# A change to a kernel

A Trainium2 kernel in Tile. Each change is traced through the code before it is run; then its result is given, and at the end why.

## The kernel

This version passes the check below. Lines that stand in the diff are not repeated here, as marked.

~~~python
import math
from collections import deque
from contextlib import ExitStack
import concourse.bass as bass
import concourse.tile as tile
from concourse import mybir
from concourse.masks import make_identity
from concourse._compat import with_exitstack
F32 = mybir.dt.float32
BF16 = mybir.dt.bfloat16
AF = mybir.ActivationFunctionType
ALU = mybir.AluOpType
AX = mybir.AxisListType
PSUM = bass.MemoryType.PSUM
P = 128
NB = 512
EPS = 1e-6
N_HEADS = 16
@with_exitstack
def tile_cond_transformer_block(
    ctx: ExitStack,
    tc: tile.TileContext,
    x: bass.AP,
    cond_t: bass.AP,
# ... lines 25 to 31 stand in the diff
):
    nc = tc.nc
    NBLK, _, C, _ = x.shape
    B = cond_t.shape[1]
    D = C * P
    NF = gh_w.shape[0]
    QB = NBLK // B
    L = QB * NB
    KT = L // P
    DH = D // N_HEADS
    HG = P // DH
    FG = 4
    HQ = 256
# ... lines 45 to 57 stand in the diff
    make_identity(nc, ident_bf)
    ones_mean = const.tile([P, P], F32, tag="ones_mean", name="ones_mean")
    nc.vector.memset(ones_mean, 1.0 / D)
    ones_sum = const.tile([P, DH], F32, tag="ones_sum", name="ones_sum")
    nc.vector.memset(ones_sum, 1.0)
    eps = const.tile([P, 1], F32, tag="eps", name="eps")
    nc.vector.memset(eps, EPS)
    NP = 3 * HG
    split = [const.tile([P, QT, P], BF16, tag=f"split{i}", name=f"split{i}") for i in range(2)]
    for t in split:
        nc.vector.memset(t, 0.0)
    pick = const.tile([NP, HG], F32, tag="pick", name="pick")
    nc.vector.tensor_reduce(pick, ident[:NP, :NP].rearrange("p (h i) -> p h i", i=3), AX.X, ALU.add)
    select = const.tile([NP, HG, P], BF16, tag="select", name="select")
    nc.vector.tensor_copy(select, pick.unsqueeze(2).to_broadcast([NP, HG, P]))
    mod = const.tile([P, 4 * C, B], F32, tag="mod", name="mod")
    condT = const.tile([P, B], F32, tag="condT", name="condT")
    modb = sb.tile([P, 4 * C], F32, tag="shift", name="modb")
    modw = sb.tile([P, 4 * D], F32, tag="b", name="modw", bufs=2)
    nc.scalar.dma_start(out=condT, in_=cond_t)
    nc.scalar.dma_start(out=modb, in_=mod_b)
# ... lines 79 to 84 stand in the diff
        for k in range(0, P, n):
            nc.tensor.matmul(dst[k : k + n, :], w[:, k : k + n], moving, start=start, stop=stop)
# ... lines 87 to 95 stand in the diff
            state[tag] = sb.tile([P, NB], F32, tag="tot", name=f"tot{tag}", bufs=1)
            nc.vector.tensor_tensor(state[tag], sq[0], sq[1], ALU.add)
        else:
            for t in sq:
                nc.vector.tensor_tensor(state[tag], state[tag], t, ALU.add)
    def norm_root(tag: str):
        pm = ps.tile([P, NB], F32, tag="w", name=f"pm{tag}")
        mm(pm, ones_mean, state.pop(tag), True, True)
        inv = sb.tile([P, NB], F32, tag="inv", name=f"inv{tag}", bufs=1)
        nc.scalar.activation(inv, pm, AF.Sqrt, bias=eps)
        state[tag] = inv
    def compact(tag: str, t, rows: int, n: int):
        inv_s[tag] = tc.dram_tile([P // rows, n], F32, name=f"sums{tag}")
        nc.scalar.dma_start(out=inv_s[tag], in_=t[0:P:rows, :])
    def take(tag: str):
        src = inv_s.pop(tag)
        few = sb.tile([P, src.shape[0] * src.shape[1] // P], F32, tag="few", name=f"few{tag}", bufs=2)
        nc.scalar.dma_start(out=few, in_=src.rearrange("h (p c) -> (h p) c", c=few.shape[1]))
        state["few", tag] = few
    def invert(tag: str):
        few = state["few", tag]
        nc.vector.reciprocal(few, few)
    def put(tag: str):
        few = state.pop(("few", tag))
        inv_s[tag] = tc.dram_tile(list(few.shape), F32, name=f"invs{tag}")
        nc.scalar.dma_start(out=inv_s[tag], in_=few)
    def spread_inverse(tag: str, t, rows: int, n: int):
        src = inv_s.pop(tag).rearrange("(h p) c -> h (p c)", p=rows)
        for h in range(P // rows):
            nc.scalar.dma_start(
                out=t[h * rows : (h + 1) * rows, :], in_=src[h : h + 1, :].to_broadcast([rows, n])
            )
    def norm_compact(tag: str):
        compact(tag, state[tag], P, NB)
    def norm_spread(tag: str):
        spread_inverse(tag, state[tag], P, NB)
    def norm_scale(dst, tag: str, c: int):
        nc.vector.tensor_tensor(dst[:, c, :], dst[:, c, :], state[tag], ALU.mult)
    def norm_mod(which: int, b: int, dst, c: int):
        nc.scalar.activation(
            dst[:, c, :],
            dst[:, c, :],
            AF.Identity,
            bias=mod[:, (2 * which + 1) * C + c, b : b + 1],
            scale=mod[:, 2 * which * C + c, b : b + 1],
        )
# ... lines 142 to 148 stand in the diff
        nc.scalar.activation(inv, pm, AF.Sqrt, bias=eps)
        nc.vector.reciprocal(inv, inv)
        state[tag] = inv
    def norm_rest(which: int, b: int, dst, tag: str):
        for c in range(C):
            norm_scale(dst, tag, c)
            norm_mod(which, b, dst, c)
    def load_modw(which: int):
        cols = slice(which * 2 * D, (which + 1) * 2 * D)
        nc.sync.dma_start(out=modw[:, cols], in_=mod_w[:, cols])
    def load_y(b: int, half: int):
        t = sb.tile([P, C, NB], F32, tag="a", name=f"y{b}_{half}", bufs=3)
        for c in range(0, C, 1 if b == 0 else C):
            to = slice(c, c + 1 if b == 0 else C)
# ... lines 163 to 173 stand in the diff
            if (b, hg) == (0, 0) and (which, half) != (1, 1):
                at = which * L + half * NB
                t = kq[0][:, at : at + NB]
            else:
                t = sb.tile([P, NB], F32, tag="st", name=f"st{b}_{hg}_{which}_{half}", bufs=2)
            nc.scalar.activation(t, pp, AF.Copy, scale=SCALE if which else 1.0)
            nc.sync.dma_start(out=kq_s[b, hg][:, which, half * NB : (half + 1) * NB], in_=t)
# ... lines 181 to 187 stand in the diff
            t = sb.tile([P, NB], F32, tag="st", name=f"sv{b}_{kt}", bufs=2)
            nc.scalar.copy(t, pp)
            nc.sync.dma_start(out=v_s[b][:, :, kt, :], in_=t.rearrange("p (a c) -> p a c", a=C))
        return evict
    def load_kq(m: int):
        n, hg = divmod(m, C)
        b, qb = divmod(n, QB)
        t = sb.tile([P, L + NB], F32, tag="kq", name=f"kq{m}", bufs=2)
        nc.sync.dma_start(out=t[:, :L], in_=kq_s[b, hg][:, 0, :])
        nc.sync.dma_start(out=t[:, L:], in_=kq_s[b, hg][:, 1, qb * NB : (qb + 1) * NB])
        kq[m] = t
    def load_v(m: int):
        n, hg = divmod(m, C)
        t = sb.tile([P, KT, P], F32, tag="v", name=f"v{m}", bufs=2)
        nc.sync.dma_start(out=t, in_=v_s[n // QB][:, hg, :, :])
        v[m] = t
    def scores(r: int):
        j, u = divmod(r, UN)
        m, qh = divmod(j, NB // HQ)
        t = kq[m]
        sc = ps_sc.tile([P, HG, 2, HQ], F32, tag="sc", name=f"sc{r}")
        q0 = L + qh * HQ
        for k in range(2):
            kt = 2 * u + k
            for i in range(HG):
                rows = slice(i * DH, (i + 1) * DH)
# ... lines 214 to 240 stand in the diff
        nc.vector.tensor_reduce(top, state.pop(("mt", j)), AX.X, ALU.max)
        to = split[j % 2][:, :, :NP].rearrange("p a (h i) -> p a h i", i=3)
        nc.vector.tensor_scalar_mul(to[:, :, :, 0], top, -1.0)
        nc.vector.tensor_tensor(top, top, to[:, :, :, 0], ALU.add)
        nc.vector.tensor_scalar_mul(to[:, :, :, 1], top, -1.0)
        nc.vector.scalar_tensor_tensor(to[:, :, :, 2], top, -1.0, to[:, :, :, 1], ALU.mult, ALU.subtract)
    def parts_T(j: int):
        pt = ps.tile([P, HQ // P, P], BF16, tag="w", name=f"pt{j}")
        for qt in range(HQ // P):
# ... lines 250 to 267 stand in the diff
    def weighted(r: int):
        j, u = divmod(r, UN)
        m = j // (NB // HQ)
        if u == 0:
            av[j] = ps_av.tile([P, HQ], F32, tag="av", name=f"av{j}")
        for k in range(2):
            kt = 2 * u + k
            for i in range(HG):
# ... lines 276 to 282 stand in the diff
    def accumulate(r: int):
        j, u = divmod(r, UN)
        if u == 0:
# ... lines 286 to 298 stand in the diff
    def sums(j: int):
# ... lines 300 to 306 stand in the diff
        nc.scalar.copy(t, state.pop(("sum", j)))
        compact(f"s{j}", t, DH, HQ)
    def sums_in(j: int):
        t = sb.tile([P, HQ], F32, tag="rec", name=f"rec{j}", bufs=2)
        spread_inverse(f"s{j}", t, DH, HQ)
        state["rec", j] = t
    def inverse(j: int):
        rec = sb.tile([P, HQ], F32, tag="rec", name=f"rec{j}", bufs=2)
        nc.vector.reciprocal(rec, state.pop(("sum", j)))
        state["rec", j] = rec
    def normalize(j: int):
        m, qh = divmod(j, NB // HQ)
        n, hg = divmod(m, C)
        rec = state.pop(("rec", j))
        if qh == 0:
            oT[n, hg] = sb.tile([P, NB], F32, tag=f"oT{hg}", name=f"oT{m}")
        nc.vector.tensor_tensor(oT[n, hg][:, qh * HQ : (qh + 1) * HQ], avs.pop(j), rec, ALU.mult)
# ... lines 324 to 345 stand in the diff
                nc.vector.tensor_tensor(res[n][:, d, :], res[n][:, d, :], x2[n][:, d, :], ALU.add)
        return evict
    def add_res(n: int):
        nc.gpsimd.dma_start(
            out=res[n].rearrange("p c q -> p (c q)"),
# ... lines 351 to 387 stand in the diff
    pinned = {}
    first = deque()
    queue = deque()
    halfway = {}
    ended = {}
    def pin(g, fn, *a):
        pinned.setdefault(g, []).append((fn, a))
    def between(g, fn, *a):
        halfway.setdefault(g, []).append((fn, a))
    def after(g, fn, *a):
        ended.setdefault(g, []).append((fn, a))
    def chains_of(b: int, half: int):
        todo = []
        for hg in range(C):
            todo.append(((load_wkq, (hg,)), project_kq, (b, hg, 0, half)))
            todo.append((None, project_kq, (b, hg, 1, half)))
        for kt in range(half * KT // 2, (half + 1) * KT // 2):
            todo.append((None, project_v, (b, kt)))
        return todo
    def enqueue(g: int, load, fn, a):
        queue.append((g, load, fn, a))
    for kt in range(KT // 2, KT):
        enqueue(0, None, project_v, (0, kt))
    for hg in range(1, C):
        enqueue(0, (load_wkq, (hg,)), project_kq, (0, hg, 0, 0))
        enqueue(0, None, project_kq, (0, hg, 0, 1))
        enqueue(0, None, project_kq, (0, hg, 1, 0))
    for hg in range(C):
        enqueue(0, (load_wkq, (hg,)), project_kq, (0, hg, 1, 1))
# ... lines 417 to 423 stand in the diff
            for k in range(2):
                after(s - 8 + k, lambda b=b, half=half, tag=tag, k=k: norm_squares(y[b, half], tag, k))
            between(s - 6, norm_root, tag)
            after(s - 5, lambda tag=tag: nc.vector.reciprocal(state[tag], state[tag]))
            for c in range(C):
                between(s - 4, lambda b=b, half=half, tag=tag, c=c: norm_scale(y[b, half], tag, c))
# ... lines 430 to 467 stand in the diff
        pin(m * MS + 4, load_v, m)
    loads = deque(load for _, load, _, _ in queue if load is not None)
    def fetch():
# ... lines 471 to 479 stand in the diff
            fetch()
        return fn(*a)
    with tc.manual_schedule(
        engines={mybir.EngineType.PE, mybir.EngineType.DVE, mybir.EngineType.Activation, mybir.EngineType.Pool}
    ):
        load_y(0, 0)
        load_modw(0)
# ... lines 487 to 493 stand in the diff
        def modulation(k: int):
            pm = ps.tile([P, 4 * C, B], F32, tag="w", name=f"pmod{k}")
            cols = slice(k * 2 * C, (k + 1) * 2 * C)
            for i in range(k * 2 * C, (k + 1) * 2 * C):
                nc.tensor.matmul(pm[:, i, :], modw[:, i * P : (i + 1) * P], condT, start=True, stop=True)
            nc.vector.tensor_tensor(
                mod[:, cols, :], pm[:, cols, :], modb[:, cols].unsqueeze(2).to_broadcast([P, 2 * C, B]), ALU.add
            )
        modulation(0)
        norm_rest(0, 0, y[0, 0], "a0_0")
        kq[0] = sb.tile([P, L + NB], F32, tag="kq", name="kq0", bufs=2)
        evicts = [project_kq(0, 0, which, 0) for which in range(2)]
        norm_sum(y[0, 1], "a0_1")
        for evict in evicts:
            evict()
        norm_rest(0, 0, y[0, 1], "a0_1")
        for kt in range(KT // 2):
            project_v(0, kt)()
            if kt == 0:
                modulation(1)
        project_kq(0, 0, 0, 1)()
        direct = NR // UN - 2
# ... lines 516 to 522 stand in the diff
            j_m = g // UN - 1
            m_on = 0 <= j_m < NR // UN
            j_s = g // UN - 2
# ... lines 526 to 549 stand in the diff
                take(f"s{j_n}")
            if kind == 3 and n_on and j_n < direct:
# ... lines 552 to 599 stand in the diff
                invert(f"s{j_n}")
# ... lines 601 to 631 stand in the diff
    from concourse.bass_utils import run_bass_kernel_spmd
    given = {k.removeprefix("L0_cond_"): np.asarray(a) for k, a in inputs.items()}
    x = given["x"]
    B, L, D = x.shape
    C = D // P
    NF = given["gate_w"].shape[0] // P
    NBLK = B * L // NB
    norms = ("g1", "b1", "g2", "b2")
    def inputs_first(w):
        return w.reshape(-1, P, C, P).transpose(0, 3, 2, 1)
    arrays = {
        "x": x.reshape(NBLK, NB, C, P).transpose(0, 3, 2, 1),
        "cond_t": given["cond_256"].T,
# ... lines 645 to 653 stand in the diff
    args = [
        nc.dram_tensor(k, a.shape, mybir.dt.from_np(a.dtype), kind="ExternalInput").ap() for k, a in arrays.items()
    ]
    args.append(nc.dram_tensor("out", arrays["in_x"].shape, F32, kind="ExternalOutput").ap())
    with tile.TileContext(nc) as tc:
        tile_cond_transformer_block(tc, *args)
    got = run_bass_kernel_spmd(nc, [arrays], core_ids=[0]).results[0]["out"]
    return got.transpose(0, 3, 2, 1).reshape(B, L, D)
~~~

## The check

Each version is built for the chip and then run in the instruction-level simulator with its race detector on. The run must end, and the outputs must be finite and agree with the reference within bounds. A version can fail by a data race, a semaphore race, a deadlock, NaN or inf, wrong values, a read of memory that it has not written, or a refusal by the build. The simulator fills memory that was never written with NaN and refuses most reads of bytes that still belong to an earlier tile. Tile gives a tile its slot at its first write; tiles of one tag take their slots in the order in which the code first writes them, while other ready work may be reordered; a deadlock over slots is found when the kernel is built.

## Change 1, to the kernel above

~~~diff
--- before.py
+++ after.py
@@ -25,7 +25,8 @@
     mod_w: bass.AP,
     mod_b: bass.AP,
     kq_w: bass.AP,
-    vo_w: bass.AP,
+    v_w: bass.AP,
+    o_w: bass.AP,
     gh_w: bass.AP,
     out_w: bass.AP,
     out: bass.AP,
@@ -45,13 +46,14 @@
     QT = HQ // P
     UN = KT // 2
     RAW = 9
-    PACE = 1.6
+    PACE = 1.5
     SCALE = 1.0 / math.sqrt(DH)
     const = ctx.enter_context(tc.tile_pool(name="const", bufs=1))
     sb = ctx.enter_context(tc.tile_pool(name="sb", bufs=1))
     ps_sc = ctx.enter_context(tc.tile_pool(name="ps_sc", bufs=1, space=PSUM))
     ps_av = ctx.enter_context(tc.tile_pool(name="ps_av", bufs=1, space=PSUM))
-    ps = ctx.enter_context(tc.tile_pool(name="ps", bufs=3, space=PSUM))
+    ps = ctx.enter_context(tc.tile_pool(name="ps", bufs=2, space=PSUM))
+    ps_b = ctx.enter_context(tc.tile_pool(name="ps_b", bufs=1, space=PSUM))
     ident = const.tile([P, P], F32, tag="ident", name="ident")
     make_identity(nc, ident)
     ident_bf = const.tile([P, P], BF16, tag="ident_bf", name="ident_bf")
@@ -79,6 +81,7 @@
     kq_s = {(b, hg): tc.dram_tile([P, 2, L], F32, name=f"kqs{b}_{hg}") for b in range(B) for hg in range(C)}
     v_s = [tc.dram_tile([P, C, KT, P], F32, name=f"vs{b}") for b in range(B)]
     inv_s = {}
+    s_w = [tc.dram_tile([P, 4, 2, P], F32, name=f"sw{f}") for f in range(NF)]
     columns = [P]
     def mm(dst, w, moving, start: bool, stop: bool):
         n = columns[0]
@@ -87,9 +90,16 @@
     y, wkq, wv, wo, kq, v = {}, {}, {}, {}, {}, {}
     raw, rmax, shift, mT, av, acc, avs, oT = {}, {}, {}, {}, {}, {}, {}, {}
     x2, res, h, fw, ow = {}, {}, {}, {}, {}
+    bank_a, bank_b, fifth = {}, {}, {}
     state = {}
+    turn = [1]
+    def bank(name: str):
+        turn[0] += 1
+        if "sums" not in state and turn[0] % 3 == 0:
+            return ps_b.tile([P, NB], F32, tag="wb", name=name)
+        return ps.tile([P, NB], F32, tag="w", name=name)
     def norm_squares(dst, tag: str, k: int):
-        sq = [sb.tile([P, NB], F32, tag="t", name=f"sq{tag}_{2 * k + i}", bufs=3) for i in range(2)]
+        sq = [sb.tile([P, NB], F32, tag="t", name=f"sq{tag}_{2 * k + i}", bufs=2) for i in range(2)]
         for i in range(2):
             nc.scalar.activation(sq[i], dst[:, 2 * k + i, :], AF.Square)
         if k == 0:
@@ -142,7 +152,7 @@
     def norm_sum(dst, tag: str):
         pm = ps.tile([P, NB], F32, tag="w", name=f"pm{tag}")
         for c in range(C):
-            sq = sb.tile([P, NB], F32, tag="t", name=f"sq{tag}_{c}", bufs=3)
+            sq = sb.tile([P, NB], F32, tag="h", name=f"sq{tag}_{c}", bufs=7)
             nc.scalar.activation(sq, dst[:, c, :], AF.Square)
             nc.tensor.matmul(pm, ones_mean, sq, start=(c == 0), stop=(c == C - 1))
         inv = sb.tile([P, NB], F32, tag="inv" if tag == "a0_0" else "tot", name=f"inv{tag}", bufs=1)
@@ -163,11 +173,11 @@
             nc.sync.dma_start(out=t[:, to, :], in_=x[b * QB + half][:, to, :])
         y[b, half] = t
     def load_wkq(hg: int):
-        t = sb.tile([P, 2, C, P], F32, tag="fw", name=f"wkq{hg}", bufs=3)
+        t = sb.tile([P, 2, C, P], F32, tag="fw", name=f"wkq{hg}", bufs=4)
         nc.sync.dma_start(out=t, in_=kq_w[hg])
         wkq[hg] = t
     def project_kq(b: int, hg: int, which: int, half: int):
-        pp = ps.tile([P, NB], F32, tag="w", name=f"pkq{b}_{hg}_{which}_{half}")
+        pp = bank(f"pkq{b}_{hg}_{which}_{half}")
         for c in range(C):
             mm(pp, wkq[hg][:, which, c, :], y[b, half][:, c, :], c == 0, c == C - 1)
         def evict():
@@ -181,7 +191,7 @@
         return evict
     def project_v(b: int, kt: int):
         half, col = divmod(kt * P, NB)
-        pp = ps.tile([P, NB], F32, tag="w", name=f"pv{b}_{kt}")
+        pp = bank(f"pv{b}_{kt}")
         for c in range(C):
             mm(pp, y[b, half][:, c, col : col + P], wv[0][:, c, :], c == 0, c == C - 1)
         def evict():
@@ -214,27 +224,22 @@
                 nc.tensor.matmul(
                     sc[:, i, k, :], t[rows, kt * P : (kt + 1) * P], t[rows, q0 : q0 + HQ], start=True, stop=True
                 )
-        raw[r] = sb.tile([P, HG, 2, HQ], F32, tag="raw", name=f"raw{r}", bufs=RAW)
+        raw[r] = sb.tile([P, 2, HG, HQ], F32, tag="raw", name=f"raw{r}", bufs=RAW)
         state["sc", r] = sc
     def keep(r: int):
-        nc.scalar.copy(raw[r], state.pop(("sc", r)))
-    def running_max(r: int):
+        nc.scalar.copy(raw[r].rearrange("p k h q -> p h k q"), state.pop(("sc", r)))
+    def running_max(r: int, k: int):
         j, u = divmod(r, UN)
-        if u == 0:
-            return
-        if u == 1:
-            rmax[j] = sb.tile([P, HG, 2, HQ], F32, tag="rmax", name=f"rmax{j}")
-            nc.vector.tensor_tensor(rmax[j], raw[r - 1], raw[r], ALU.max)
-        else:
-            nc.vector.tensor_tensor(rmax[j], rmax[j], raw[r], ALU.max)
-    def fold_max(j: int):
-        t = rmax[j]
-        nc.vector.tensor_tensor(t[:, :, 0, :], t[:, :, 0, :], t[:, :, 1, :], ALU.max)
+        if u:
+            nc.vector.tensor_tensor(rmax[j], rmax[j], raw[r][:, k, :, :], ALU.max)
+        elif k:
+            rmax[j] = sb.tile([P, HG, HQ], F32, tag="rmax", name=f"rmax{j}")
+            nc.vector.tensor_tensor(rmax[j], raw[r][:, 0, :, :], raw[r][:, 1, :, :], ALU.max)
     def max_T(j: int):
         pt = ps_sc.tile([P, HQ // P, HG, P], F32, tag="sc", name=f"mt{j}")
         for qt in range(HQ // P):
             for i in range(HG):
-                nc.tensor.transpose(pt[:, qt, i, :], rmax[j][:, i, 0, qt * P : (qt + 1) * P], ident)
+                nc.tensor.transpose(pt[:, qt, i, :], rmax[j][:, i, qt * P : (qt + 1) * P], ident)
         state["mt", j] = pt
     def parts(j: int):
         top = sb.tile([P, HQ // P, HG], F32, tag="top", name=f"top{j}")
@@ -250,18 +255,17 @@
             nc.tensor.transpose(pt[:, qt, :], split[j % 2][:, qt, :], ident_bf)
         mT[j] = sb.tile([NP, HQ], BF16, tag="mT", name=f"mT{j}", bufs=2)
         nc.scalar.copy(mT[j], pt[:NP, :, :].rearrange("p a b -> p (a b)"))
-    def spread(j: int):
-        shift[j] = sb.tile([P, HG, HQ], F32, tag="shift", name=f"shift{j}")
-        t = mT.pop(j)
-        for k in range(0, HG, 2):
-            pp = ps.tile([P, 2, HQ], F32, tag="w", name=f"sp{j}_{k}")
-            for i in range(2):
-                nc.tensor.matmul(pp[:, i, :], select[:, k + i, :], t, start=True, stop=True)
-            nc.scalar.copy(shift[j][:, k : k + 2, :], pp)
+    def spread(j: int, k: int):
+        if k == 0:
+            shift[j] = sb.tile([P, HG, HQ], F32, tag="shift", name=f"shift{j}")
+        pp = ps.tile([P, 2, HQ], F32, tag="w", name=f"sp{j}_{k}")
+        for i in range(2):
+            nc.tensor.matmul(pp[:, i, :], select[:, k + i, :], mT[j], start=True, stop=True)
+        nc.scalar.copy(shift[j][:, k : k + 2, :], pp)
     def shifted(r: int):
         t = raw[r]
         nc.vector.tensor_tensor(
-            t, t, shift[r // UN].unsqueeze(2).to_broadcast([P, HG, 2, HQ]), ALU.add
+            t, t, shift[r // UN].unsqueeze(1).to_broadcast([P, 2, HG, HQ]), ALU.add
         )
     def exponential(r: int):
         nc.scalar.activation(raw[r], raw[r], AF.Exp)
@@ -276,7 +280,7 @@
                 nc.tensor.matmul(
                     av[j][i * DH : (i + 1) * DH, :],
                     v[m][:, kt, i * DH : (i + 1) * DH],
-                    raw[r][:, i, k, :],
+                    raw[r][:, k, i, :],
                     start=(kt == 0),
                     stop=(kt == KT - 1),
                 )
@@ -286,13 +290,13 @@
             acc[j] = raw[r]
         else:
             nc.gpsimd.dma_start(
-                out=acc[j].rearrange("p h k q -> p (h k q)"),
-                in_=raw[r].rearrange("p h k q -> p (h k q)"),
+                out=acc[j].rearrange("p k h q -> p (k h q)"),
+                in_=raw[r].rearrange("p k h q -> p (k h q)"),
                 accum_op=ALU.add,
             )
     def fold_sum(j: int):
         t = acc[j]
-        nc.gpsimd.dma_start(out=t[:, :, 0, :], in_=t[:, :, 1, :], accum_op=ALU.add)
+        nc.vector.tensor_tensor(t[:, 0, :, :], t[:, 0, :, :], t[:, 1, :, :], ALU.add)
     def take_av(j: int):
         avs[j] = sb.tile([P, HQ], F32, tag="avs", name=f"avs{j}", bufs=3)
         nc.scalar.copy(avs[j], av.pop(j))
@@ -300,7 +304,7 @@
         total = ps.tile([P, HQ], F32, tag="w", name=f"sum{j}")
         a = acc.pop(j)
         for i in range(HG):
-            nc.tensor.matmul(total[i * DH : (i + 1) * DH, :], ones_sum, a[:, i, 0, :], start=True, stop=True)
+            nc.tensor.matmul(total[i * DH : (i + 1) * DH, :], ones_sum, a[:, 0, i, :], start=True, stop=True)
         state["sum", j] = total
     def sums_out(j: int):
         t = sb.tile([P, HQ], F32, tag="rec", name=f"total{j}", bufs=2)
@@ -324,22 +328,15 @@
     def load_res(n: int):
         res[n] = sb.tile([P, C, NB], F32, tag="b", name=f"res{n}", bufs=2)
         nc.sync.dma_start(out=res[n], in_=x[n])
-    def load_wo(n: int):
-        t = sb.tile([P, C, D], F32, tag="a", name=f"wo{n}", bufs=3)
-        nc.sync.dma_start(out=t, in_=vo_w[1])
-        for d in range(C):
-            wo[d] = t[:, :, d * P : (d + 1) * P]
+    def load_wo(n: int, d: int):
+        wo[n, d] = sb.tile([P, C, P], F32, tag="ow", name=f"wo{n}_{d}", bufs=4)
+        nc.sync.dma_start(out=wo[n, d], in_=o_w[d])
     def project_out(n: int, d: int):
         if d == 0:
             x2[n] = sb.tile([P, C, NB], F32, tag="a", name=f"x2_{n}", bufs=3)
-        if n == 0 and d % 2 == 0:
-            t = sb.tile([P, C, 2 * P], F32, tag="fw", name=f"wo{n}_{d}", bufs=3)
-            nc.sync.dma_start(out=t, in_=vo_w[1][:, :, d * P : (d + 2) * P])
-            for i in range(2):
-                wo[d + i] = t[:, :, i * P : (i + 1) * P]
-        pp = ps.tile([P, NB], F32, tag="w", name=f"po{n}_{d}")
+        pp = bank(f"po{n}_{d}")
         for c in range(C):
-            mm(pp, wo[d][:, c, :], oT[n, c], c == 0, c == C - 1)
+            mm(pp, wo[n, d][:, c, :], oT[n, c], c == 0, c == C - 1)
         def evict():
             nc.vector.tensor_tensor(x2[n][:, d, :], pp, res[n][:, d, :], ALU.add)
             if n == NBLK - 1:
@@ -351,37 +348,94 @@
             in_=x2[n].rearrange("p c q -> p (c q)"),
             accum_op=ALU.add,
         )
-    def load_f(n: int, f: int):
-        t = sb.tile([P, 2, C, P], F32, tag="fw", name=f"fw{n}_{f}", bufs=3)
-        nc.sync.dma_start(out=t, in_=gh_w[f])
-        fw[n, f] = t
-        t = sb.tile([P, D], F32, tag="ow", name=f"ow{n}_{f}", bufs=FG + 1)
-        nc.sync.dma_start(out=t, in_=out_w[f])
-        ow[n, f] = t
-    def hidden(n: int, f: int, a: int):
-        pp = ps.tile([P, NB], F32, tag="w", name=f"ph{n}_{f}_{a}")
-        for c in range(C):
-            mm(pp, fw[n, f][:, a, c, :], x2[n][:, c, :], c == 0, c == C - 1)
-        def evict():
-            if a == 0:
-                t = sb.tile([P, NB], F32, tag="t", name=f"t{n}_{f}", bufs=3)
-                nc.scalar.activation(t, pp, AF.Tanh, scale=0.5)
-                h[n, f] = sb.tile([P, NB], F32, tag="h", name=f"h{n}_{f}", bufs=FG + 1)
-                nc.vector.scalar_tensor_tensor(h[n, f], t, 1.0, pp, ALU.add, ALU.mult)
-            else:
-                nc.vector.tensor_tensor(h[n, f], pp, h[n, f], ALU.mult)
-        return evict
-    def contract(n: int, g: int, d: int):
-        pp = ps.tile([P, NB], F32, tag="w", name=f"pc{n}_{g}_{d}")
-        for k in range(FG):
-            f = g * FG + k
-            mm(pp, ow[n, f][:, d * P : (d + 1) * P], h[n, f], k == 0, k == FG - 1)
-        def evict():
-            r = res[n][:, d, :]
-            nc.vector.scalar_tensor_tensor(r, pp, 0.5, r, ALU.mult, ALU.add)
-            if g == NF // FG - 1:
-                nc.sync.dma_start(out=out[n][:, d, :], in_=r)
-        return evict
+    def weight_sums(f: int, step: int):
+        if step == 0:
+            state["gh", f] = sb.tile([P, 2, C, P], F32, tag="fw", name=f"gh{f}", bufs=4)
+            nc.sync.dma_start(out=state["gh", f], in_=gh_w[f])
+        else:
+            t = state.pop(("gh", f))
+            a11, a12, a21, a22 = (t[:, i, k : k + 2, :] for i in range(2) for k in (0, 2))
+            o = sb.tile([P, 4, 2, P], F32, tag="fw", name=f"s{f}", bufs=4)
+            nc.vector.tensor_tensor(o[:, 0], a21, a22, ALU.add)
+            nc.vector.tensor_tensor(o[:, 1], o[:, 0], a11, ALU.subtract)
+            nc.vector.tensor_tensor(o[:, 2], a11, a21, ALU.subtract)
+            nc.vector.tensor_tensor(o[:, 3], a12, o[:, 1], ALU.subtract)
+            nc.sync.dma_start(out=s_w[f], in_=o)
+    def tokens(n: int):
+        return [x2[n][:, k : k + 2, i * HQ : (i + 1) * HQ] for k in (0, 2) for i in range(2)]
+    def token_sums(n: int, i: int):
+        b11, b12, b21, b22 = tokens(n)
+        if "sums" not in state:
+            state["sums"] = sb.tile([P, 4, 2, HQ], F32, tag="a", name="sums", bufs=3)
+        t = state["sums"]
+        if i == 0:
+            nc.vector.tensor_tensor(t[:, 0], b12, b11, ALU.subtract)
+        elif i == 1:
+            nc.vector.tensor_tensor(t[:, 1], b22, t[:, 0], ALU.subtract)
+        elif i == 2:
+            nc.vector.tensor_tensor(b12, b22, b12, ALU.subtract)
+        else:
+            nc.vector.tensor_tensor(t[:, 2], b21, t[:, 1], ALU.subtract)
+    def load_f(p: int, part: int):
+        f = p % NF
+        fw[p, part] = sb.tile([P, 4, 2, P], F32, tag="fw", name=f"fw{p}_{part}", bufs=4)
+        if part == 0:
+            nc.sync.dma_start(out=fw[p, 0][:, 0:2], in_=gh_w[f][:, 0].rearrange("p (a c) o -> p a c o", a=2))
+            nc.sync.dma_start(out=fw[p, 0][:, 2:4], in_=s_w[f][:, 0:2])
+        else:
+            nc.sync.dma_start(out=fw[p, 1][:, 0:2], in_=s_w[f][:, 2:4])
+            nc.sync.dma_start(out=fw[p, 1][:, 2], in_=gh_w[f][:, 1, 2:4])
+    def product(dst, w, moving, start: bool = False):
+        for k in range(2):
+            mm(dst, w[:, k, :], moving[:, k, :], start and k == 0, k == 1)
+    LEFT, RIGHT = slice(0, HQ), slice(HQ, NB)
+    def pair_15(p: int):
+        b11 = tokens(p // NF)[0]
+        a = bank_a[p] = ps.tile([P, NB], F32, tag="w", name=f"pa{p}")
+        product(a[:, LEFT], fw[p, 0][:, 0], b11, True)
+        product(a[:, RIGHT], fw[p, 0][:, 2], state["sums"][:, 0])
+    def take_5(p: int):
+        fifth[p] = sb.tile([P, HQ], F32, tag="st", name=f"p5_{p}", bufs=2)
+        nc.scalar.copy(fifth[p], bank_a[p][:, RIGHT])
+    def add_15(p: int):
+        a = bank_a[p]
+        nc.vector.tensor_tensor(a[:, RIGHT], a[:, LEFT], fifth[p], ALU.add)
+    def pair_26(p: int):
+        a = bank_a[p]
+        product(a[:, LEFT], fw[p, 0][:, 1], tokens(p // NF)[2])
+        product(a[:, RIGHT], fw[p, 0][:, 3], state["sums"][:, 1])
+    def copy_156(p: int):
+        bank_b[p] = ps_b.tile([P, NB], F32, tag="wb", name=f"pb{p}")
+        nc.scalar.copy(bank_b[p][:, RIGHT], bank_a[p][:, RIGHT])
+    def pair_7(p: int):
+        product(bank_b[p][:, RIGHT], fw[p, 1][:, 0], tokens(p // NF)[1])
+    def sub_5(p: int):
+        b = bank_b[p]
+        nc.vector.tensor_tensor(b[:, LEFT], b[:, RIGHT], fifth.pop(p), ALU.subtract)
+    def pair_3(p: int):
+        product(bank_a[p][:, RIGHT], fw[p, 1][:, 1], tokens(p // NF)[3])
+    def pair_4(p: int):
+        product(bank_b[p][:, LEFT], fw[p, 1][:, 2], state["sums"][:, 2])
+    def gate_tanh(p: int):
+        state["t", p] = sb.tile([P, NB], F32, tag="t", name=f"t{p}", bufs=2)
+        nc.scalar.activation(state["t", p], bank_a[p], AF.Tanh, scale=0.5)
+    def gate(p: int):
+        h[p] = sb.tile([P, NB], F32, tag="h", name=f"h{p}", bufs=7)
+        nc.vector.scalar_tensor_tensor(h[p], state.pop(("t", p)), 1.0, bank_a.pop(p), ALU.add, ALU.mult)
+    def hidden(p: int):
+        nc.vector.tensor_tensor(h[p], bank_b.pop(p), h[p], ALU.mult)
+    def load_ow(q: int):
+        ow[q] = sb.tile([P, FG, P], F32, tag="ow", name=f"ow{q}", bufs=4)
+        nc.sync.dma_start(out=ow[q], in_=out_w[q // C % (NF // FG), q % C])
+    def contract(q: int, pp, passes):
+        for k in passes:
+            mm(pp, ow[q][:, k, :], h[q // C * FG + k], k == 0, k == FG - 1)
+    def take_contract(q: int, pp):
+        n, d = q // NF, q % C
+        r = res[n][:, d, :]
+        nc.vector.scalar_tensor_tensor(r, pp, 0.5, r, ALU.mult, ALU.add)
+        if q // C % (NF // FG) == NF // FG - 1:
+            nc.sync.dma_start(out=out[n][:, d, :], in_=r)
     NR = NBLK * C * (NB // HQ) * UN
     BS = C * (NB // HQ) * UN
     MS = BS // C
@@ -417,7 +471,7 @@
     for b in range(1, B):
         for half in range(QB):
             s = math.ceil((len(queue) + 1) / PACE)
-            if s > BS + 14:
+            if s > BS + 15:
                 s += 2
             tag = f"a{b}_{half}"
             pin(max(s - 10, 0), load_y, b, half)
@@ -430,38 +484,35 @@
                 after(s - 4 + c // 2, lambda b=b, half=half, c=c: norm_mod(0, b, y[b, half], c))
             for load, fn, a in chains_of(b, half):
                 enqueue(s, load, fn, a)
+    FS = BS + 28
+    for f in range(NF):
+        after(3 * f + 4, weight_sums, f, 0)
+        after(3 * f + 6, weight_sums, f, 1)
     for n in range(NBLK):
         g0 = (n + 1) * BS
-        pin(g0 - 2, load_res, n)
-        if n:
-            pin(g0 + 3, load_wo, n)
+        pin(g0 + 6, load_res, n)
+        go = g0 + (14 if n < NBLK - 1 else 8)
         for d in range(C):
-            first.append((g0 + (14 if n < NBLK - 1 else 8), None, project_out, (n, d)))
+            first.append((go, None, project_out, (n, d)))
+            pin(go - 3 + (d // 2 * 4 if n else 0), load_wo, n, d)
         if n < NBLK - 1:
             tag = f"f{n}"
-            after(g0 + 17, add_res, n)
+            after(g0 + 18, add_res, n)
             for k in range(2):
-                after(g0 + 16 + k, lambda n=n, tag=tag, k=k: norm_squares(x2[n], tag, k))
-            between(g0 + 18, norm_root, tag)
-            between(g0 + 18, norm_compact, tag)
+                after(g0 + 17, lambda n=n, tag=tag, k=k: norm_squares(x2[n], tag, k))
+            after(g0 + 18, norm_root, tag)
+            after(g0 + 18, norm_compact, tag)
             after(g0 + 19, take, tag)
             between(g0 + 21, invert, tag)
             after(g0 + 21, put, tag)
             between(g0 + 23, norm_spread, tag)
             for c in range(C):
-                after(g0 + 24 + c // 2, lambda n=n, tag=tag, c=c: norm_scale(x2[n], tag, c))
+                after(g0 + 24, lambda n=n, tag=tag, c=c: norm_scale(x2[n], tag, c))
             for c in range(C):
-                after(g0 + 25 + c // 2, lambda n=n, c=c: norm_mod(1, n // QB, x2[n], c))
-            g1 = g0 + 27
-        else:
-            g1 = 1 << 20
-        for g in range(NF // FG):
-            for k in range(FG):
-                for a in range(2):
-                    load = None if a else (load_f, (n, g * FG + k))
-                    enqueue(g1, load, hidden, (n, g * FG + k, a))
-            for d in range(C):
-                enqueue(g1, None, contract, (n, g, d))
+                between(g0 + 25, lambda n=n, c=c: norm_mod(1, n // QB, x2[n], c))
+            for i in range(3):
+                after(g0 + 26, token_sums, n, i)
+            between(g0 + 27, token_sums, n, 3)
     for m in range(1, NBLK * C):
         pin(m * MS - 2, load_kq, m)
     for m in range(NBLK * C):
@@ -471,9 +522,9 @@
         if loads:
             load, a = loads.popleft()
             load(*a)
-    def chain(g: int):
+    def chain(g: int, spare: int = 0):
         q = first if first and first[0][0] <= g else queue
-        if not q or q[0][0] > g:
+        if not q or (g >= 0 and q[0][0] > g) or (q is queue and len(q) <= spare):
             return None
         _, load, fn, a = q.popleft()
         if load is not None:
@@ -487,7 +538,7 @@
         load_wkq(0)
         load_y(0, 1)
         wv[0] = sb.tile([P, C, D], F32, tag="b", name="wv", bufs=2)
-        nc.sync.dma_start(out=wv[0], in_=vo_w[0])
+        nc.sync.dma_start(out=wv[0], in_=v_w)
         load_modw(1)
         fetch()
         norm_sum(y[0, 0], "a0_0")
@@ -516,7 +567,26 @@
         late = None
         credit = 0.0
         g = 0
-        while g < NR + 10 or pinned or ended:
+        END = NR + 12
+        NP_ = NBLK * NF
+        def filler(p: int, tail: bool = False):
+            q = p - FG
+            if q < 0:
+                evict = chain(-1)
+                return (lambda: None), (lambda: None), evict
+            if tail:
+                pp = ps_av.tile([P, NB], F32, tag="av", name=f"pc{q}")
+            else:
+                pp = ps.tile([P, NB], F32, tag="w", name=f"pc{q}")
+            if q + 1 < NP_:
+                load_ow(q + 1)
+            half = FG // 2
+            return (
+                (lambda: contract(q, pp, range(half))),
+                (lambda: contract(q, pp, range(half, FG))),
+                (lambda: take_contract(q, pp)),
+            )
+        while g < END:
             kind = g % UN
             r_x, r_v = g - UN - 1, g - UN - 2
             x_on, v_on = 0 <= r_x < NR, 0 <= r_v < NR
@@ -526,24 +596,30 @@
             s_on = 0 <= j_s < NR // UN
             j_n = g // UN - 3
             n_on = 0 <= j_n < NR // UN
+            j_o = g // UN - 4
+            o_on = 0 <= j_o < direct
+            ffn = g >= FS
+            p = (g - FS) // 2
+            even = g % 2 == 0
             columns[0] = DH
+            if kind == 1 and m_on:
+                spread(j_m, 0)
             if g < NR:
                 scores(g)
-            if x_on and kind in (2, 3):
+            if kind == 1 and m_on:
+                spread(j_m, 2)
+                mT.pop(j_m)
+            if kind == 3 and s_on:
+                fold_sum(j_s)
+            if kind == 0 and n_on and j_n >= direct:
+                inverse(j_n)
+            if x_on:
                 shifted(r_x)
             if late is not None:
                 late()
                 late = None
-            if kind == 0:
-                if n_on and j_n >= direct:
-                    inverse(j_n)
-                if x_on:
-                    shifted(r_x)
-                if n_on:
-                    if j_n >= direct:
-                        normalize(j_n)
-            j_o = g // UN - 4
-            o_on = 0 <= j_o < direct
+            if kind == 0 and n_on and j_n >= direct:
+                normalize(j_n)
             if kind == 2 and o_on:
                 normalize(j_o)
             if kind == 1 and n_on and j_n < direct:
@@ -552,48 +628,97 @@
                 put(f"s{j_n}")
             for fn, a in pinned.pop(g, []):
                 fn(*a)
-            if kind == 1 and m_on:
-                spread(j_m)
             if g < NR:
                 keep(g)
-            if kind == 1 and x_on:
-                shifted(r_x)
-            if x_on:
-                exponential(r_x)
             if v_on:
                 weighted(r_v)
                 accumulate(r_v)
-            if kind == 2 and s_on:
-                fold_sum(j_s)
             if kind == 0 and o_on:
                 sums_in(j_o)
             if kind == 1 and s_on:
                 take_av(j_s)
-            credit = min(credit + (PACE), 2.9)
             due = bool(first) and first[0][0] <= g
-            evict = None
-            if credit >= 1 or due or kind == 0:
-                evict = chain(g)
-                credit -= evict is not None
-            if kind == 3 and s_on:
-                sums(j_s)
-                if j_s < direct:
+            if not ffn:
+                if x_on:
+                    exponential(r_x)
+                credit = min(credit + PACE, 2.9)
+                evict = None
+                if credit >= 1 or due or kind == 0:
+                    evict = chain(g, FG)
+                    credit -= evict is not None
+                if kind == 3 and s_on:
+                    sums(j_s)
                     sums_out(j_s)
-            if g < NR:
-                running_max(g)
-            if evict is not None:
-                evict()
-            if kind == 3 and g < NR:
-                fold_max(g // UN)
-            for fn, a in halfway.pop(g, []):
-                fn(*a)
-            if kind == 0 and m_on:
-                columns[0] = P
-                max_T(j_m)
-                parts(j_m)
-            if credit >= 1 or due or kind == 0:
-                late = chain(g)
-                credit -= late is not None
+                if g < NR:
+                    running_max(g, 0)
+                    running_max(g, 1)
+                if evict is not None:
+                    evict()
+                for fn, a in halfway.pop(g, []):
+                    fn(*a)
+                if kind == 0 and m_on:
+                    columns[0] = P
+                    max_T(j_m)
+                    parts(j_m)
+                if g == FS - 1:
+                    columns[0] = DH
+                    pair_15(0)
+                    take_5(0)
+                    add_15(0)
+                elif credit >= 1 or due or kind == 0:
+                    late = chain(g, FG)
+                    credit -= late is not None
+                if g in (FS - 4, FS - 3):
+                    load_f(0, g - FS + 4)
+                if g == FS - 1:
+                    load_f(1, 0)
+            elif even:
+                load_f(p + 1, 1)
+                pair_26(p)
+                copy_156(p)
+                if x_on:
+                    exponential(r_x)
+                if kind == 0 and m_on:
+                    max_T(j_m)
+                    parts(j_m)
+                one, two, evict = filler(p)
+                one()
+                two()
+                if g < NR:
+                    running_max(g, 0)
+                    running_max(g, 1)
+                if evict is not None:
+                    evict()
+                for fn, a in halfway.pop(g, []):
+                    fn(*a)
+            else:
+                load_f(p + 2, 0)
+                if due or len(queue) > FG:
+                    chain(g)()
+                pair_7(p)
+                sub_5(p)
+                pair_3(p)
+                gate_tanh(p)
+                if x_on:
+                    exponential(r_x)
+                pair_15(p + 1)
+                take_5(p + 1)
+                if g < NR:
+                    running_max(g, 0)
+                gate(p)
+                if g < NR:
+                    running_max(g, 1)
+                add_15(p + 1)
+                pair_4(p)
+                hidden(p)
+                if due:
+                    chain(g)()
+                if kind == 3 and s_on:
+                    sums(j_s)
+                    if j_s < direct:
+                        sums_out(j_s)
+                for fn, a in halfway.pop(g, []):
+                    fn(*a)
             if kind == 0 and m_on:
                 parts_T(j_m)
             if kind == 2 and n_on and j_n < direct:
@@ -601,31 +726,60 @@
             columns[0] = DH
             for fn, a in ended.pop(g, []):
                 fn(*a)
+            if g == FS + 2 * FG - 2:
+                load_ow(0)
             g += 1
-        columns[0] = P
-        if late is not None:
-            late()
+        assert not (pinned or halfway or ended or queue or first)
         n = NBLK - 1
-        held = sum(a[0] < n for _, _, _, a in queue)
         squares = []
-        for c, tag in enumerate(("st", "st", "tot", "inv")):
-            sq = sb.tile([P, NB], F32, tag=tag, name=f"sqf{n}_{c}", bufs=2 if tag == "st" else 1)
+        for c, tag in enumerate(("t", "t", "tot", "inv")):
+            sq = sb.tile([P, NB], F32, tag=tag, name=f"sqf{n}_{c}", bufs=2 if tag == "t" else 1)
             nc.scalar.activation(sq, x2[n][:, c, :], AF.Square)
             squares.append(sq)
-        for _ in range(2):
-            chain(1 << 30)()
-        pm = ps.tile([P, NB], F32, tag="w", name=f"pmf{n}")
-        for c in range(C):
-            nc.tensor.matmul(pm, ones_mean, squares[c], start=(c == 0), stop=(c == C - 1))
-        inv = sb.tile([P, NB], F32, tag="tot", name=f"invf{n}", bufs=1)
-        nc.scalar.activation(inv, pm, AF.Sqrt, bias=eps)
-        nc.vector.reciprocal(inv, inv)
-        state[f"f{n}"] = inv
-        for _ in range(2, held):
-            chain(1 << 30)()
-        norm_rest(1, n // QB, x2[n], f"f{n}")
-        while first or queue:
-            chain(1 << 30)()
+        p0 = (END - FS) // 2
+        for p in range(p0, NP_):
+            if p + 1 < NP_:
+                load_f(p + 1, 1)
+            pair_26(p)
+            copy_156(p)
+            if p == n * NF - 1:
+                token_sums(n, 0)
+                token_sums(n, 1)
+                token_sums(n, 2)
+            one, two, evict = filler(p, True)
+            one()
+            if p + 2 < NP_:
+                load_f(p + 2, 0)
+            pair_7(p)
+            sub_5(p)
+            pair_3(p)
+            gate_tanh(p)
+            gate(p)
+            if p + 1 < NP_:
+                pair_15(p + 1)
+                take_5(p + 1)
+                add_15(p + 1)
+            pair_4(p)
+            hidden(p)
+            if p == n * NF - 1:
+                token_sums(n, 3)
+            two()
+            evict()
+            if p == p0:
+                pm = ps.tile([P, NB], F32, tag="w", name=f"pmf{n}")
+                for c in range(C):
+                    nc.tensor.matmul(pm, ones_mean, squares[c], start=(c == 0), stop=(c == C - 1))
+                inv = sb.tile([P, NB], F32, tag="tot", name=f"invf{n}", bufs=1)
+                nc.scalar.activation(inv, pm, AF.Sqrt, bias=eps)
+                nc.vector.reciprocal(inv, inv)
+                state[f"f{n}"] = inv
+            if p == p0 + 1:
+                norm_rest(1, n // QB, x2[n], f"f{n}")
+        for p in range(NP_, NP_ + FG):
+            one, two, evict = filler(p)
+            one()
+            two()
+            evict()
 def kernel(**inputs):
     import numpy as np
     import concourse.bacc as bacc
@@ -645,9 +799,10 @@
         "mod_w": np.concatenate([given[f"{n}w"].T for n in norms], axis=1),
         "mod_b": np.concatenate([given[f"{n}b"].reshape(C, P) for n in norms], axis=0).T,
         "kq_w": np.stack([inputs_first(given["Wk"]), inputs_first(given["Wq"])], axis=2),
-        "vo_w": np.stack([given[w].reshape(D, C, P).transpose(2, 1, 0) for w in ("Wv", "Wo")]),
+        "v_w": given["Wv"].reshape(D, C, P).transpose(2, 1, 0),
+        "o_w": inputs_first(given["Wo"]),
         "gh_w": np.stack([inputs_first(given["gate_w"]), inputs_first(given["hid_w"])], axis=2),
-        "out_w": given["out_w"].reshape(D, NF, P).transpose(1, 2, 0),
+        "out_w": given["out_w"].reshape(C, P, NF // 4, 4, P).transpose(2, 0, 4, 3, 1),
     }
     arrays = {f"in_{k}": np.ascontiguousarray(a) for k, a in arrays.items()}
     nc = bacc.Bacc("TRN2", target_bir_lowering=False, num_devices=1)
~~~

### Trace

1. The hunks, in order.
- Signature: `vo_w` becomes `v_w`, `o_w`.
- Pools: `ps` ("w") drops to 2 banks; `ps_b` ("wb") has 1; DRAM `s_w`.
- `bank()` rotates "w"/"wb"; tag "t" bufs 2; `norm_sum` squares move to "h"; "fw" bufs 4.
- `raw` becomes [P,2,HG,HQ]; `running_max` per k; `spread` per k; `fold_sum` on VectorE.
- `load_wo` per d under "ow".
- The FFN becomes a seven-product scheme in `bank_a` ("w") and `bank_b` ("wb").
- Pins, `chain(spare)`, `filler`, main loop, tail, host layouts.

2. Sizes. `tokens` uses chunks 0..3, so C=4, D=512, DH=32, HG=4. Kinds 0..3 give UN=4, KT=8, L=1024, QB=2, BS=32, FS=60. B and NF are not printed. One block per BS steps at 2 steps per p needs NF=16. Then block 1's token sums (g0=64, steps 90, 91) precede `pair_15(16)` at g=91, which is consistent. PSUM: "sc" 8 KiB = 4 banks, av 1, w 2, wb 1: 8 banks. The SBUF total cannot be formed.

3. Algebra. S1=a21+a22, S2=S1−a11, S3=a11−a21, S4=a12−S2. T1=b12−b11, T2=b22−T1, T3=b22−b12 (in place in b12), `t[:,2]`=b21−T2.
- Left of a: a11·b11 + a12·b21.
- Right of a: P1+P5+P6+S4·b22.
- Right of b: P1+P5+P6+P7.
- Left of b: that −P5 + a22(b21−T2).
These are the four Winograd outputs. `fw[p,0]` = a11,a12,S1,S2 and `fw[p,1]` = S3,S4,a22 match their uses. Slot `fw[p,1][:,3]` is never read.

4. Written-bits in `bank_a`. The Trainium skill, "PSUM — Partial Sum Buffer", states that a start matmul clears the bits of the whole bank over the quadrants written. It also states that VectorE and ScalarE writes leave the bits alone. `pair_15` has start only at LEFT k=0, once per quadrant through `mm`. RIGHT k=0 finds clear bits and overwrites; k=1 adds. `add_15` overwrites RIGHT with bits still set, so `pair_26` and `pair_3` add. Only one PSUM input per VectorE instruction: `fifth` and `t` are SBUF.

5. Written-bits in `bank_b`. Is any start issued there? `copy_156` is a ScalarE write, and `pair_7` and `pair_4` use start=False, so they add only where bits are already set. `turn` starts at 1, so the second `bank()` call (turn 3) takes "wb". Each such chain writes all 512 columns and 128 partitions, leaving every bit set. After `"sums" in state` (step 58) `bank()` returns only "w". No later start touches "wb", so the bits stay set and the adds hold.

6. The "sums" tile persists in tag "a", one of 3 slots. At step 58, y[1,0] and y[1,1] may be live together with x2[0]. Count the queue for batch 0: 4+9+4=17 chains, so s=ceil(18/1.5)=12 for half 0. Then 29 chains give s=20 for half 1, so y[1,1] loads at step 10. y[0,0], y[0,1] and y[1,0] (step 2) already hold three slots. y[0,0]'s last reader is chain 13, about step 9 at pace 1.5, which is close to 10. The load is a DMA waiting on matmuls that do not wait on it, except through SP-issued weight loads. The queue holds 41 chains with spare 4. The last four (`project_v(1,4..7)`, reading y[1,1]) are left for `filler` at p=0..3, steps 60..66. At step 46, x2[0] takes y[0,*]'s slot. y[1,0]'s chains end near step 20, so at step 58 the live set is y[1,1], x2[0], sums: three slots. x2[1] at step 78 replaces y[1,1], done by step 66. x2[2] at 110 replaces x2[0], done by 91. This count takes B=2.

7. Are the late V chains in time? `load_v(m)` for batch 1 has m=8, pinned at 8·8+4=68, after step 66. `bank()` gives "w" there, beside `bank_a[p]`: two slots.

8. "w" slots, even FFN step. `bank_a[p]` is live from the previous odd step. `spread` (kind 1) falls on odd steps; `parts_T` at kind 0 comes after the filler's evict; `norm_root` at g0+18 comes at the end of an even step. Each of these uses the one free slot and is released at once.

9. "w" slots, odd step.
- `spread`: each `pp` is freed by its copy.
- `chain(g)()`: evicted immediately.
- `pair_15(p+1)` takes the second slot; `gate(p)` then frees `bank_a[p]`, so the later `chain` and `sums` find a slot.
- At kind 3 with j_s ≥ direct, `total` stays until `inverse` at the top of the next step, before the filler. It fits.
- At g=59 (kind 3): `evict` is done, `sums_out` frees `total`, and `pair_15(0)` runs with `late` cleared.

10. `project_out` during the FFN. For n=0, go=46 is non-FFN: two chains per step, ending at 47 with `late` at 48. `norm_squares` runs after 49. For n=1, go=78 is even, so chains run at 79 (two) and 81 (two), and squares after 64+17=81 follow them. For n=3, NR=128, go=136: chains at 137 and 139, END=140, so `first` is empty. The `load_wo` pins are 75,75,79,79, and pinned work precedes the chains. The last normalize is at j=31, step 136, before 137.

11. "ow" (4 slots) at step 79: wo0 and wo1 from step 75, the prefetched `ow[q+1]`, then wo2 takes the fourth slot and wo3 waits. At step 78, `load_ow(q+1)` ran with ow[q], wo0, wo1: four slots, and ow[q] was freed in that step. wo3 needs wo0, freed by the chain at 79. That chain needs `load_f` data, which are SP DMAs outside the manual engine set. `pair_7(p)` weights were loaded a step earlier in any case, so no cycle forms.

12. "b" slots (2): wv lives until step 66. res[0] is loaded at 38 in modw's slot, and res[1] at 70 in wv's slot. res[2] at 102 needs res[0], whose last contract is q=15, p=19, step 98, so it is free. In `take_contract`, res[1] is first used at q=16, step 100, after `add_res` at 82.

13. "h" (7 slots). Contracts q=0..3 run at p=4..7 and read h0..3. `gate(7)` at the odd step follows q=3, so h4..h6 plus h7 remain. The peak is at `gate(6)`: h0..h6, exactly 7.

14. "fw". `weight_sums` ends at 3·15+6=51, before `load_f(0,0)` at 56. While it runs, "fw" holds a prefetched wkq, the current wkq, gh and o: 4 slots. The details of `fetch` are not traced here. In the FFN at an odd step, (p,1), (p+1,0), (p+1,1), (p+2,0) make four, and (p,0) was freed by `pair_26`.

15. The tail. p0=40. The "t" squares hold both slots from before the loop, and `gate_tanh(40)` allocates a "t" tile. The squares' only readers are the `pm` matmuls at the end of p=40. On PE these come after `pair_4(40)` and `two()`. Does any PE instruction before them wait on the tanh? `pair_15(41)` takes the second "w" slot, since the filler uses av. `pair_4` needs `sub_5` only, and `two()` reads h36..39 for q=36, which are already made. `pm` itself needs a "w" slot: `bank_a[40]` and `bank_a[41]` hold both. `bank_a[40]` is freed by `gate(40)`, which needs the tanh. `bank_a[41]` is freed only in p=41, by `gate(41)`, which is behind `gate(40)` on VectorE. So the tanh waits for a "t" slot, the "t" slot waits on the `pm` matmuls, `pm` waits for a "w" slot, and that slot waits on the tanh. Both squares read x2[3] and are written first in code order. The cycle is closed.

16. Weighing. The algebra, the written-bits and the main-loop slots close. The tail cycle of step 15 holds on every schedule and is found at build. An SBUF refusal cannot be excluded, but the expected failure is the slot deadlock.

Verdict before the run: it deadlocks (chance of passing: 4 in 100).

### Result

The version deadlocked.

~~~text
DeadlockException: Deadlock detected!
Tile t104_22660 (needed by I-22661, InstActivation from kernel.py::421) is waiting for a slot of tag 't' of pool 'sb' (bufs=2); all of that tag's slots are held by sqf7_0_22600, sqf7_1_22602.
Tile fw107_0_22742 (needed by I-22743, InstDMACopy from kernel.py::383) is waiting for a slot of tag 'fw' of pool 'sb' (bufs=4); all of that tag's slots are held by fw105_0_22509, fw105_1_22608, fw106_0_22640, fw106_1_22710.
Tile pmf7_22702 (needed by I-22703, InstMatmult from kernel.py::771) is waiting for a slot of tag 'w' of pool 'ps' (bufs=2); all of that tag's slots are held by pa104_22550, pa105_22664.
Tile ow105_23022 (needed by I-23023, InstDMACopy from kernel.py::429) is waiting for a slot of tag 'ow' of pool 'sb' (bufs=4); all of that tag's slots are held by ow101_22630, ow102_22732, ow103_22834, ow104_22928.
If the tiles on a line above must be live at the same time, raise bufs= for their tag or give some of them another tag.
  line 813, in kernel: with tile.TileContext(nc) as tc:
~~~

## Trying a fix

Step 15 found this cycle. In the message `t104` lacks a "t" slot held by `sqf7_0` and `sqf7_1`, and `pmf7` lacks a "w" slot held by `pa104` and `pa105`. The `fw107_0` and `ow105` lines follow from it. The `pm` block must precede `gate_tanh(104)` and `pair_15(105)`.

~~~diff
--- before.py
+++ after.py
@@ -749,4 +749,12 @@
             one, two, evict = filler(p, True)
             one()
+            if p == p0:
+                pm = ps.tile([P, NB], F32, tag="w", name=f"pmf{n}")
+                for c in range(C):
+                    nc.tensor.matmul(pm, ones_mean, squares[c], start=(c == 0), stop=(c == C - 1))
+                inv = sb.tile([P, NB], F32, tag="tot", name=f"invf{n}", bufs=1)
+                nc.scalar.activation(inv, pm, AF.Sqrt, bias=eps)
+                nc.vector.reciprocal(inv, inv)
+                state[f"f{n}"] = inv
             if p + 2 < NP_:
                 load_f(p + 2, 0)
@@ -766,12 +774,4 @@
             two()
             evict()
-            if p == p0:
-                pm = ps.tile([P, NB], F32, tag="w", name=f"pmf{n}")
-                for c in range(C):
-                    nc.tensor.matmul(pm, ones_mean, squares[c], start=(c == 0), stop=(c == C - 1))
-                inv = sb.tile([P, NB], F32, tag="tot", name=f"invf{n}", bufs=1)
-                nc.scalar.activation(inv, pm, AF.Sqrt, bias=eps)
-                nc.vector.reciprocal(inv, inv)
-                state[f"f{n}"] = inv
             if p == p0 + 1:
                 norm_rest(1, n // QB, x2[n], f"f{n}")
~~~

After `one()` at p=104 only `bank_a[104]` holds a "w" slot, so `pm` takes the other. Its matmuls free both "t" squares before the tanh, and the Sqrt frees `pm` before `pair_15(105)`. `inv` takes "tot" once its square is read. No tile is added, so space is unchanged. The filler stays in the "av" bank. What remains is a race or wrong values that the build failure hid, chiefly in the written-bits of "wb". Chance of passing: 83 in 100.

The patched version stopped with an error in the simulator.

~~~text
RuntimeError: I-4427: start=False matmul into pa0_4418 outside an open accumulation group in that PSUM bank (none started, already stopped, or the data belongs to another group): missing start=True?
~~~

### A second try, on top of the first

The first fault is gone: the build ends, and a second one that it hid shows in the simulator. `mm` issues four matmuls per pass at `columns[0] = DH`. After `pa0_4418`, the two LEFT passes of `pair_15(0)` are I-4419 to I-4426, the last four with `stop`. I-4427 is the first RIGHT matmul, with `start=False`, in a closed group. Change 1's `product` brings this about, and `pair_26`, `pair_3`, `pair_7` and `pair_4` repeat it; `bank_b` is never started at all. The repair must give each of the seven products a whole group of its own. VectorE then adds them, with one PSUM input per instruction. The "st" tile holds P1 and P5, later P1+P5+P6 and the seed for `pair_4`. Leaving groups open would still leave `bank_b` unstarted.

~~~diff
--- before.py
+++ after.py
@@ -386,19 +386,16 @@
             nc.sync.dma_start(out=fw[p, 1][:, 0:2], in_=s_w[f][:, 2:4])
             nc.sync.dma_start(out=fw[p, 1][:, 2], in_=gh_w[f][:, 1, 2:4])
-    def product(dst, w, moving, start: bool = False):
+    def product(dst, w, moving):
         for k in range(2):
-            mm(dst, w[:, k, :], moving[:, k, :], start and k == 0, k == 1)
+            mm(dst, w[:, k, :], moving[:, k, :], k == 0, k == 1)
     LEFT, RIGHT = slice(0, HQ), slice(HQ, NB)
     def pair_15(p: int):
         b11 = tokens(p // NF)[0]
         a = bank_a[p] = ps.tile([P, NB], F32, tag="w", name=f"pa{p}")
-        product(a[:, LEFT], fw[p, 0][:, 0], b11, True)
+        product(a[:, LEFT], fw[p, 0][:, 0], b11)
         product(a[:, RIGHT], fw[p, 0][:, 2], state["sums"][:, 0])
     def take_5(p: int):
-        fifth[p] = sb.tile([P, HQ], F32, tag="st", name=f"p5_{p}", bufs=2)
-        nc.scalar.copy(fifth[p], bank_a[p][:, RIGHT])
-    def add_15(p: int):
-        a = bank_a[p]
-        nc.vector.tensor_tensor(a[:, RIGHT], a[:, LEFT], fifth[p], ALU.add)
+        fifth[p] = sb.tile([P, NB], F32, tag="st", name=f"p5_{p}", bufs=2)
+        nc.scalar.copy(fifth[p], bank_a[p])
     def pair_26(p: int):
         a = bank_a[p]
@@ -406,15 +403,24 @@
         product(a[:, RIGHT], fw[p, 0][:, 3], state["sums"][:, 1])
     def copy_156(p: int):
+        s = fifth[p]
+        a = bank_a[p].rearrange("p (k q) -> p k q", k=2)
+        nc.vector.tensor_tensor(a, a, s[:, LEFT].unsqueeze(1).to_broadcast([P, 2, HQ]), ALU.add)
+        nc.vector.tensor_tensor(s[:, LEFT], bank_a[p][:, RIGHT], s[:, RIGHT], ALU.add)
+    def pair_7(p: int):
         bank_b[p] = ps_b.tile([P, NB], F32, tag="wb", name=f"pb{p}")
-        nc.scalar.copy(bank_b[p][:, RIGHT], bank_a[p][:, RIGHT])
-    def pair_7(p: int):
         product(bank_b[p][:, RIGHT], fw[p, 1][:, 0], tokens(p // NF)[1])
     def sub_5(p: int):
         b = bank_b[p]
-        nc.vector.tensor_tensor(b[:, LEFT], b[:, RIGHT], fifth.pop(p), ALU.subtract)
+        s = fifth[p]
+        nc.vector.tensor_tensor(b[:, RIGHT], b[:, RIGHT], s[:, LEFT], ALU.add)
+        nc.vector.tensor_tensor(s[:, RIGHT], b[:, RIGHT], s[:, RIGHT], ALU.subtract)
     def pair_3(p: int):
-        product(bank_a[p][:, RIGHT], fw[p, 1][:, 1], tokens(p // NF)[3])
+        a = bank_a[p]
+        product(a[:, RIGHT], fw[p, 1][:, 1], tokens(p // NF)[3])
+        nc.vector.tensor_tensor(a[:, RIGHT], a[:, RIGHT], fifth[p][:, LEFT], ALU.add)
     def pair_4(p: int):
-        product(bank_b[p][:, LEFT], fw[p, 1][:, 2], state["sums"][:, 2])
+        b = bank_b[p]
+        product(b[:, LEFT], fw[p, 1][:, 2], state["sums"][:, 2])
+        nc.vector.tensor_tensor(b[:, LEFT], b[:, LEFT], fifth.pop(p)[:, RIGHT], ALU.add)
     def gate_tanh(p: int):
         state["t", p] = sb.tile([P, NB], F32, tag="t", name=f"t{p}", bufs=2)
@@ -665,5 +671,4 @@
                     pair_15(0)
                     take_5(0)
-                    add_15(0)
                 elif credit >= 1 or due or kind == 0:
                     late = chain(g, FG)
@@ -709,5 +714,4 @@
                 if g < NR:
                     running_max(g, 1)
-                add_15(p + 1)
                 pair_4(p)
                 hidden(p)
@@ -767,5 +771,4 @@
                 pair_15(p + 1)
                 take_5(p + 1)
-                add_15(p + 1)
             pair_4(p)
             hidden(p)
~~~

Every group now starts and stops in two passes, so no FFN product accumulates outside one; the four outputs keep their algebra. A start leaves the other half's data in place. `fifth` grows to the 512 columns that "st" tiles already have, so no slot grows. Two live `fifth` tiles fill "st", and `pair_4(p)` frees the older; late V chains add only a wait. The risks are faults further on and six VectorE additions or subtractions per `p` instead of two. Chance of passing: 70 in 100.

The patched version passed the check.

The pass confirms that the slot cycle is gone and that whole groups satisfy the simulator, though not which hunk was needed; the patched version was not run on a chip. The patch cures both faults for the check. It keeps the seven products but gives up accumulating them in PSUM onto seeded sums: VectorE combines them, and `copy_156` leaves ScalarE.

The first cause's "must precede `gate_tanh(104)` and `pair_15(105)`" is too strong: free tags for the two squares would also open the cycle, and so would placing the `pm` block after `gate_tanh(104)` but before `pair_15(105)`, since `pm` would still find the second "w" slot. The second try's "must give each of the seven products a whole group of its own" is also too strong: a seed can be put through TensorE by an identity matmul with a start, which opens the group that the next product adds to.

## Why change 1 failed

The rule comes from the check and the message: a tile takes a slot at its first write, in code order within its tag. It holds it until its last access, read or write, finishes. In the kernel before the change the squares sat under "st", "st", "tot", "inv", apart from the tanh's "t", and `ps` had three "w" slots.

The second run gives a second rule. For the simulator, a `start=False` matmul issued as in this kernel needs an accumulation group that is open in its PSUM bank and quadrant, and a `stop` there closes it. By the message's wording, written-bits that an earlier matmul left behind do not count as an open group; the run stopped before it reached such a case. Before the change `hidden` and `contract` each ran one group, from a start at the first pass to a stop at the last, and read the bank only afterwards. `product` stopped after its own two passes. The next one, which stopped the run, wrote the other half of the bank without a start, and later products added onto a finished result or onto engine-written data.

On a chip. The build stops while the instructions are being ordered, so no program exists and nothing reaches a chip.

The trace in hindsight. Step 15 decided the first run, with the right cycle but wrong indices from step 6's guess "takes B=2"; `sqf7` gives NBLK=8, B=4.
- Step 2: the token sum of step 91 does not "precede `pair_15(16)`". It runs at the end of that step, after `pair_4(15)` has read the old one; `pair_15(16)` needs only the sums of step 90.
- Step 6: "41 chains" is 17+6·12=89; "`project_v(1,4..7)`, reading y[1,1]" is batch 3, y[3,1]. The slot count of tag "a" names the wrong tiles too: y[3,0] and y[3,1] are loaded at steps 34 and 44, so x2[0] at step 46 does not take "y[0,*]'s slot", and the y[1,1] of steps 58 and 78 is y[3,1]. x2[1] and x2[2] are first written at steps 79 and 111, not 78 and 110, because in the FFN steps those chains run only at odd steps.
- Step 7 therefore tested "m=8"; batch 3 starts at m=24, step 196.
- Step 10: "n=3, NR=128, go=136", "END=140", "j=31, step 136" are n=7, 256, 264, 268, j=63, step 264; the "chains at 137 and 139" run at 265 and 267.
- Step 11: the chain at 79 reads wo0 and `oT`, not "`load_f` data", and the weights of `pair_7(p)` are loaded three steps earlier, not one.
- Step 15: "p0=40", "q=36", "x2[3]" are 104, 100, x2[7]; "h36..39" is h100..103 and index 41 is 105.

NF=16 (step 2) was inferred; step 14 rested on `fetch`, which it did not trace. No SBUF refusal appeared.

Steps 4 and 5 followed the written-bits but not the simulator's rule on groups, so step 16's "the written-bits" close missed the second fault. The patched version starts every product anew and no longer relies on left-over bits, so its pass does not confirm those two steps. It keeps the four outputs of step 3 but forms them by other additions.

To carry over. When a long-lived tile is moved to another tag, or a pool's `bufs` is cut, list every allocation of that tag between the tile's first write and its last access. Then check whether that access needs a slot of another tag whose holders wait on those allocations. To satisfy the simulator with matmuls issued as in this kernel, also find for each `start=False` matmul the start that opened its group and check that no `stop` on the same bank and quadrant lies between them.
